# A change to a kernel

A Trainium2 kernel in Tile for eight cores. Each change is traced through the code before it is run; then its result is given, and at the end why.

## The inputs

From the reference program:

~~~python
kernel_name = 'mk_seq_postln_d1_jaxref_r8_4d3ddc'
~~~

The reference program's inputs, by name, type and shape, before any split over the cores:

~~~text
L0_attn_x: bfloat16 [16, 512, 128]
L0_attn_Wq: bfloat16 [128, 128]
L0_attn_Wk: bfloat16 [128, 128]
L0_attn_Wv: bfloat16 [128, 128]
L0_attn_Wo: bfloat16 [128, 128]
L0_attn_bo: bfloat16 [128]
L0_ffn_gamma: bfloat16 [128]
L0_ffn_beta: bfloat16 [128]
L0_ffn_Wg: bfloat16 [8, 128]
L0_ffn_W1: bfloat16 [8, 128, 512]
L0_ffn_b1: bfloat16 [8, 512]
L0_ffn_W2: bfloat16 [8, 512, 128]
L0_ffn_b2: bfloat16 [8, 128]
~~~

## The kernel

This version passes the check below.

~~~python
from contextlib import ExitStack
import ml_dtypes
import numpy as np
import concourse.bass as bass
import concourse.tile as tile
from concourse import mybir
from concourse.libnrt import (
    PhysicalAddress,
    get_dma_mask_from_physical,
    logical_to_physical_core_id,
)
BF = mybir.dt.bfloat16
F32 = mybir.dt.float32
ALU = mybir.AluOpType
ACT = mybir.ActivationFunctionType
AX = mybir.AxisListType
ET = mybir.EngineType
_N_CORES = 8
EPS = 1e-5
NB, S, D = 2, 512, 128
H, HD = 16, 8
E, F = 8, 512
def input_shard_spec():
    return {"L0_attn_x": (("core_a", "core_b", "hbm"), None, None)}
def _const_tables():
    p = np.arange(128)
    ident = np.eye(128, dtype=np.float32)
    maskv = (p[:, None] // 32 == np.arange(32)[None, :] // 8).astype(np.float32)
    tri = (np.arange(32)[None, :] >= p[:, None] % 32).astype(np.float32)
    maskk = np.repeat(((p[:, None] % 32) // 8 == np.arange(4)[None, :]), 32, axis=1).astype(np.float32)
    return np.concatenate([ident, maskk, maskv, tri], axis=1).astype(ml_dtypes.bfloat16)
UNITS = [[0]] + [[i, 16 - i] for i in range(1, 8)] + [[8]]
STEPS = [(kbs, pr) for kbs in UNITS for pr in range(2)]
SCALE = float(1.0 / np.sqrt(8.0))
def kernel(tc: tile.TileContext, ins: dict, outs: list) -> None:
    nc = tc.nc
    cbf_d = nc.inline_tensor(_const_tables(), name="cbf")
    with ExitStack() as ctx:
        _body(tc, nc, ctx, ins, outs[0], cbf_d)
def _body(tc, nc, ctx, ins, out, cbf_d):
    x = ins["L0_attn_x"]
    V, P, A, T = nc.vector, nc.gpsimd, nc.scalar, nc.tensor
    const = ctx.enter_context(tc.sbuf_pool(name="const", bufs=1))
    work = ctx.enter_context(tc.sbuf_pool(name="work", bufs=2))
    ptp = ctx.enter_context(tc.sbuf_pool(name="ptp", bufs=9))
    hp = ctx.enter_context(tc.sbuf_pool(name="hp", bufs=5))
    drp = ctx.enter_context(tc.tile_pool(name="drp", bufs=2, space=bass.MemoryType.DRAM))
    ps_m = ctx.enter_context(tc.psum_pool(name="ps_m", bufs=2))
    actx = ctx.enter_context(ExitStack())
    ps_sc = actx.enter_context(tc.psum_pool(name="ps_sc", bufs=2, reuse_waits="tile"))
    ps_nd = actx.enter_context(tc.psum_pool(name="ps_nd", bufs=1, reuse_waits="tile"))
    ctx.enter_context(tc.manual_schedule())
    x_sb = [const.tile([128, 4, D], BF, name=f"x_sb{b}") for b in range(NB)]
    cbf = const.tile([128, 320], BF, name="cbf_sb")
    wq = const.tile([128, 128], BF, name="wq")
    wk = const.tile([128, 128], BF, name="wk")
    wv = const.tile([128, 128], BF, name="wv")
    wo = const.tile([128, 128], BF, name="wo")
    nc.sync.dma_start(out=x_sb[0][:], in_=x[0].rearrange("(p t) d -> p t d", t=4))
    A.dma_start(out=cbf[:], in_=cbf_d[:])
    nc.sync.dma_start(out=wk[:], in_=ins["L0_attn_Wk"][:])
    A.dma_start(out=wq[:], in_=ins["L0_attn_Wq"][:])
    nc.sync.dma_start(out=wv[:], in_=ins["L0_attn_Wv"][:])
    nc.sync.dma_start(out=x_sb[1][:], in_=x[1].rearrange("(p t) d -> p t d", t=4))
    nc.sync.dma_start(out=wo[:], in_=ins["L0_attn_Wo"][:])
    ident = cbf[:, 0:128]
    maskk = cbf[:, 128:256].rearrange("p (j c) -> p j c", j=4)
    maskv = cbf[:, 256:288]
    tri = cbf[:, 288:320]
    dummy = const.tile([128, 512], BF, name="dummy")
    V.memset(dummy[:], 0.0)
    warm = const.tile([128, 1], F32, name="warm")
    V.memset(warm[:], 0.0)
    A.activation(warm[:], warm[:], ACT.Tanh)
    A.activation(warm[:], warm[:], ACT.Exp)
    nhalf = const.tile([128, 8], F32, name="nhalf")
    P.memset(nhalf[:], -0.5)
    bo_bc = const.tile([128, D], BF, name="bo_bc")
    P.dma_start(out=bo_bc[:], in_=ins["L0_attn_bo"][:].partition_broadcast(128))
    gam = const.tile([128, 1], BF, name="gam")
    bet = const.tile([128, 1], BF, name="bet")
    P.dma_start(out=gam[:], in_=ins["L0_ffn_gamma"][:].rearrange("(d o) -> d o", o=1))
    P.dma_start(out=bet[:], in_=ins["L0_ffn_beta"][:].rearrange("(d o) -> d o", o=1))
    wg = const.tile([8, 128], BF, name="wg")
    P.dma_start(out=wg[:], in_=ins["L0_ffn_Wg"][:])
    b1sb = const.tile([32, 128], BF, name="b1sb")
    P.dma_start(out=b1sb[:], in_=ins["L0_ffn_b1"].rearrange("e (c p) -> (e c) p", p=128))
    b2sb = const.tile([8, 128], BF, name="b2sb")
    P.dma_start(out=b2sb[:], in_=ins["L0_ffn_b2"][:])
    w1 = const.tile([128, E, F], BF, name="w1")
    w2 = const.tile([128, E, 4, D], BF, name="w2")
    for e in range(0, E, 2):
        nc.sync.dma_start(out=w1[:, e:e + 2, :], in_=ins["L0_ffn_W1"][e:e + 2].rearrange("e d f -> d e f"))
        nc.sync.dma_start(out=w2[:, e:e + 2], in_=ins["L0_ffn_W2"][e:e + 2].rearrange("e (c p) d -> p e c d", p=128))
    xb = [const.tile([128, 4, D], F32, name=f"xb{b}") for b in range(NB)]
    qt = [const.tile([128, S], BF, name=f"qt{b}") for b in range(NB)]
    xt = [const.tile([128, S], BF, name=f"xt{b}") for b in range(NB)]
    kbd = [const.tile([128, 16, 4, 32], BF, name=f"kbd{b}") for b in range(NB)]
    vbd = [const.tile([128, 16, 4, 32], BF, name=f"vbd{b}") for b in range(NB)]
    wgt = const.tile([128, 8], BF, name="wgt")
    b1t = const.tile([128, 32], F32, name="b1t")
    gt = [const.tile([128, 4, 8], F32, name=f"gt{b}") for b in range(NB)]
    x2 = [const.tile([128, 4, D], F32, name=f"x2{b}") for b in range(NB)]
    xnt = [const.tile([128, S], BF, name=f"xnt{b}") for b in range(NB)]
    acc = [const.tile([128, 4, D], F32, name=f"acc{b}") for b in range(NB)]
    attnT = [const.tile([128, 16, 32], BF, name=f"attnT{b}") for b in range(NB)]
    mine = [const.tile([128, 4, D], BF, name=f"mine{b}") for b in range(NB)]
    recv = [const.tile([128, _N_CORES, 4, D], BF, name=f"recv{b}") for b in range(NB)]
    def prep_small():
        t = ps_m.tile([128, 512], BF, name="misc")
        T.transpose(t[:, 0:8], wg[:], ident[0:8, 0:8])
        T.transpose(t[:, 8:40], b1sb[:], ident[0:32, 0:32])
        V.tensor_copy(out=wgt[:], in_=t[:, 0:8])
        V.tensor_copy(out=b1t[:], in_=t[:, 8:40])
    def prep_xt(b):
        t = ps_m.tile([128, 4, 128], BF, name="misc")
        for i in range(4):
            T.transpose(t[:, i], x_sb[b][:, i, :], ident)
        V.tensor_copy(out=xt[b][:].rearrange("d (p t) -> d t p", t=4), in_=t[:])
    kt = [const.tile([128, 16, 32], BF, name=f"kt{b}") for b in range(NB)]
    def evac(eng, o, i):
        if eng is A:
            A.copy(out=o, in_=i)
        else:
            eng.tensor_copy(out=o, in_=i)
    def prep_k(b, eng):
        t = ps_m.tile([128, 512], F32, name="misc")
        T.matmul(t[:], wk[:], xt[b][:], start=True, stop=True)
        evac(eng, kt[b][:].rearrange("p k c -> p (k c)"), t[:])
    def prep_kbd(b, k4, eng):
        eng.tensor_tensor(out=kbd[b][:, k4 * 4:k4 * 4 + 4], in0=kt[b][:, k4 * 4:k4 * 4 + 4].unsqueeze(2).to_broadcast([128, 4, 4, 32]),
                          in1=maskk.unsqueeze(1).to_broadcast([128, 4, 4, 32]), op=ALU.mult)
    def prep_q(b, eng):
        t = ps_m.tile([128, 512], F32, name="misc")
        T.matmul(t[:], wq[:], xt[b][:], start=True, stop=True)
        evac(eng, qt[b][:], t[:])
    def prep_v(b, k4):
        t = ps_m.tile([128, 512], F32, name="misc")
        for i in range(4):
            kb = k4 * 4 + i
            for j in range(4):
                T.matmul(t[32 * j:32 * j + 32, i * 128:(i + 1) * 128], xt[b][:, kb * 32:kb * 32 + 32], wv[:],
                         start=True, stop=True, skip_group_check=True)
        V.tensor_tensor(out=vbd[b][:, k4 * 4:k4 * 4 + 4].rearrange("p k g c -> p (k g) c"),
                        in0=t[:].rearrange("p (a c) -> p a c", c=32),
                        in1=maskv.unsqueeze(1).to_broadcast([128, 16, 32]), op=ALU.mult)
    sct, ptt, ndt = {}, {}, {}
    def wid(kbs):
        return sum(512 - 32 * kb for kb in kbs)
    def att_s(b, n):
        kbs, pr = STEPS[n]
        sc = ps_sc.tile([128, 2, 512], F32, name="sc")
        c0 = 0
        for kb in kbs:
            w = 512 - 32 * kb
            for gi in range(2):
                g = pr * 2 + gi
                T.matmul(sc[:, gi, c0:c0 + w], kbd[b][32 * g:32 * g + 32, kb].rearrange("p j c -> p (j c)"),
                         qt[b][32 * g:32 * g + 32, 32 * kb:512], start=True, stop=True)
            c0 += w
        pt = ptp.tile([128, 2, 512], BF, name="pt")
        A.activation(pt[:, :, 0:c0], sc[:, :, 0:c0], ACT.Exp, scale=SCALE)
        ptt[b, n] = pt
    def att_tri(b, n):
        kbs, pr = STEPS[n]
        pt = ptt[b, n]
        c0 = 0
        for kb in kbs:
            V.tensor_tensor(out=pt[:, :, c0:c0 + 32], in0=pt[:, :, c0:c0 + 32],
                            in1=tri.unsqueeze(1).to_broadcast([128, 2, 32]), op=ALU.mult)
            c0 += 512 - 32 * kb
    def att_pv(b, u):
        kbs = UNITS[u]
        pts = [ptt.pop((b, 2 * u + pr)) for pr in range(2)]
        if b not in ndt:
            ndt[b] = [ps_nd.tile([128, S], F32, name=f"nd{i}") for i in range(2)]
        if u and not (b == 0 and 3 <= u <= 6):
            for g in range(4):
                T.matmul(ndt[b][0][32 * g:32 * g + 32, 0:320], dummy[:, 0:32], dummy[:, 0:320], start=False, stop=False,
                         skip_group_check=True)
        c0 = 0
        for kb in kbs:
            w = 512 - 32 * kb
            for half in range(2):
                for g in range(4):
                    dn = half ^ (g // 2)
                    lhs = maskv if dn else vbd[b][:, kb, g, :]
                    T.matmul(ndt[b][dn][32 * g:32 * g + 32, 32 * kb:512], lhs, pts[g // 2][:, g % 2, c0:c0 + w],
                             start=kb == 0, stop=kb == 8, skip_group_check=True)
            c0 += w
    rect, att_t, scr = {}, {}, {}
    def att_norm(b):
        num, den = ndt[b]
        dt_ = work.tile([128, 16, 4, 8], F32, name="dent")
        rc = work.tile([128, 16, 4], F32, name="rc")
        rec = work.tile([128, S], F32, name="rec")
        at = work.tile([128, 16, 32], BF, name="at")
        scr[b] = drp.tile([128, S], BF, name="scr")
        V.transpose(dt_[:].rearrange("p k j d -> p (k j d)"), den[:])
        V.reciprocal(rc[:], dt_[:, :, :, 0])
        V.transpose(rec[:].rearrange("p (k j d) -> p k j d", j=4, d=8), rc[:].unsqueeze(3).to_broadcast([128, 16, 4, 8]))
        yield
        V.tensor_tensor(out=at[:].rearrange("p i q -> p q i"), in0=num[:].rearrange("p (q i) -> p q i", i=16),
                        in1=rec[:].rearrange("p (q i) -> p q i", i=16), op=ALU.mult)
        nc.sync.dma_start(out=scr[b][:], in_=at[:].rearrange("p i q -> p (i q)"))
        src = scr[b][:].rearrange("(h d) (q c) -> d q h c", d=8, c=32)
        for i in range(8):
            eng = P if i % 3 == 2 else nc.sync
            eng.dma_start(out=attnT[b][i::8], in_=src[i])
        yield
    xdone, accd = set(), set()
    phase = ["att"]
    def w(us):
        n = us / 0.93 if phase[0] == "att" else us * 1.5 / 0.571
        for _ in range(max(1, round(n))):
            yield
    def ffn_pre(b):
        pj = ps_m.tile([128, 4, D], F32, name="misc")
        av = attnT[b][:].rearrange("p h c -> p (h c)")
        for t in range(4):
            T.matmul(pj[:, t], av[:, t::4], wo[:], start=True, stop=True)
        z = work.tile([128, 4, D], F32, name="z")
        V.tensor_tensor(out=z[:], in0=pj[:], in1=xb[b][:], op=ALU.add)
        st = work.tile([128, 4, 6], F32, name="st")
        mv = work.tile([128, 4, 2], F32, name="mv")
        for i in range(4):
            V.bn_stats(st[:, i], z[:, i])
        for i in range(4):
            V.bn_aggr(mv[:, i], st[:, i])
        vv = work.tile([128, 2, 4], F32, name="vv")
        V.tensor_scalar(vv[:, 0], mv[:, :, 1], EPS, None, op0=ALU.add)
        V.tensor_scalar(vv[:, 1], mv[:, :, 1], 1.0 + EPS, EPS * EPS, op0=ALU.mult, op1=ALU.add)
        rr = work.tile([128, 2, 4], F32, name="rr")
        for k in (1, 0):
            P.tensor_tensor(out=rr[:, k], in0=vv[:, k], in1=nhalf[:, 0:4], op=ALU.pow)
        r1x2 = work.tile([128, 4], F32, name="r1x2")
        P.tensor_scalar(r1x2[:], rr[:, 0], 2.0, None, op0=ALU.mult)
        for i in range(4):
            P.tensor_scalar(x2[b][:, i], z[:, i], mv[:, i, 0:1], r1x2[:, i:i + 1], op0=ALU.subtract, op1=ALU.mult)
        yield from w(3.0)
        xh = work.tile([128, 4, D], BF, name="xh")
        for i in range(4):
            V.tensor_scalar(xh[:, i], z[:, i], mv[:, i, 0:1], rr[:, 1, i:i + 1], op0=ALU.subtract, op1=ALU.mult)
        yield from w(1.2)
        t = ps_m.tile([128, 512], BF, name="misc")
        for i in range(4):
            T.transpose(t[:, i * 128:(i + 1) * 128], xh[:, i, :], ident)
        V.tensor_scalar(xnt[b][:], t[:], gam[:], bet[:], op0=ALU.mult, op1=ALU.add)
        xdone.add(b)
        yield from w(1.2)
        lg = ps_m.tile([128, 4, 8], F32, name="misc")
        for i in range(4):
            T.matmul(lg[:, i], xnt[b][:, i * 128:(i + 1) * 128], wgt[:], start=True, stop=True)
        lgs = work.tile([128, 4, 8], F32, name="lgs")
        V.tensor_copy(out=lgs[:], in_=lg[:])
        m8 = work.tile([128, 4, 8], F32, name="m8")
        for i in range(4):
            V.max(m8[:, i], lgs[:, i])
        ex = work.tile([128, 4, 8], F32, name="ex")
        V.tensor_tensor(out=ex[:], in0=lgs[:], in1=m8[:, :, 0:1].to_broadcast([128, 4, 8]), op=ALU.subtract)
        msk = work.tile([128, 4, 8], F32, name="msk")
        V.tensor_tensor(out=msk[:], in0=lgs[:], in1=m8[:, :, 1:2].to_broadcast([128, 4, 8]), op=ALU.is_ge)
        yield from w(1.5)
        A.activation(ex[:], ex[:], ACT.Tanh, scale=0.5)
        yield from w(0.5)
        V.tensor_scalar(ex[:], ex[:], -1.0, 1.0, op0=ALU.mult, op1=ALU.add)
        V.reciprocal(ex[:], ex[:])
        V.tensor_scalar(ex[:], ex[:], 2.0, -1.0, op0=ALU.mult, op1=ALU.add)
        zs = work.tile([128, 4], F32, name="zs")
        V.tensor_reduce(zs[:], ex[:], axis=AX.X, op=ALU.add)
        V.tensor_tensor(out=ex[:], in0=ex[:], in1=msk[:], op=ALU.mult)
        ts = work.tile([128, 4], F32, name="ts")
        V.tensor_reduce(ts[:], ex[:], axis=AX.X, op=ALU.add)
        V.scalar_tensor_tensor(ts[:], zs[:], 1e-9, ts[:], op0=ALU.mult, op1=ALU.add)
        V.reciprocal(ts[:], ts[:])
        V.tensor_tensor(out=gt[b][:], in0=ex[:], in1=ts[:].unsqueeze(2).to_broadcast([128, 4, 8]), op=ALU.mult)
        gtb = work.tile([128, 4, 8], BF, name="gtb")
        V.tensor_copy(out=gtb[:], in_=gt[b][:])
        yield from w(2.6)
        t = ps_m.tile([128, 512], BF, name="misc")
        for i in range(4):
            T.transpose(t[0:8, i * 128:(i + 1) * 128], gtb[:, i, :], ident)
        gtt = work.tile([8, S], BF, name="gtt")
        V.tensor_copy(out=gtt[:], in_=t[0:8, :])
        yield from w(0.8)
        t = ps_m.tile([128, 4, D], F32, name="misc")
        for i in range(4):
            T.matmul(t[:, i], gtt[:, i * 128:(i + 1) * 128], b2sb[:], start=True, stop=True)
        V.tensor_tensor(out=acc[b][:], in0=t[:], in1=x2[b][:], op=ALU.add)
        accd.add(b)
        yield
    htt = {}
    def moe_up(b, e, c):
        if c == 0:
            htt[b, e] = hp.tile([128, 4, S], BF, name="ht")
        ht = htt[b, e]
        hps = mpool[0].tile([128, 512], F32, name="hps")
        T.matmul(hps[:], w1[:, e, c * 128:(c + 1) * 128], xnt[b][:], start=True, stop=True)
        A.activation(ht[:, c], hps[:], ACT.Gelu_apprx_tanh, bias=b1t[:, e * 4 + c:e * 4 + c + 1])
    yt = {}
    def moe_down(b, e, i, late=False):
        ht = htt[b, e]
        if i == 0:
            yt[0] = mpool[1].tile([128, 4, D], F32, name="y")
        y = yt[0]
        for c in range(4):
            T.matmul(y[:, i], ht[:, c, i * 128:(i + 1) * 128], w2[:, e, c], start=c == 0, stop=c == 3)
        if late:
            combine(b, e, y, (i,))
        elif i == 3:
            pend.append((b, e, y, range(4)))
    pend = []
    def combine(b, e, y, ks):
        for k in ks:
            V.scalar_tensor_tensor(acc[b][:, k], y[:, k], gt[b][:, k, e:e + 1], acc[b][:, k], op0=ALU.mult, op1=ALU.add)
    def flush():
        while pend and pend[0][0] in accd:
            combine(*pend.pop(0))
    def warmup(n, cols):
        for _ in range(n):
            T.matmul(wps[0][:, 0:cols], dummy[:, 0:128], dummy[:, 0:cols], start=True, stop=True, skip_group_check=True)
    def final_ln(b, lo=0, hi=4):
        n = hi - lo
        st = work.tile([128, 4, 6], F32, name="stf")
        mv = work.tile([128, 4, 2], F32, name="mvf")
        for i in range(lo, hi):
            V.bn_stats(st[:, i], acc[b][:, i])
        yield
        for i in range(lo, hi):
            V.bn_aggr(mv[:, i], st[:, i])
        v3 = work.tile([128, 4], F32, name="v3")
        V.tensor_scalar(v3[:, 0:n], mv[:, lo:hi, 1], EPS, None, op0=ALU.add)
        r3 = work.tile([128, 4], F32, name="r3")
        P.tensor_tensor(out=r3[:, 0:n], in0=v3[:, 0:n], in1=nhalf[:, 0:n], op=ALU.pow)
        yield
        yield
        yield
        for i in range(lo, hi):
            V.tensor_scalar(mine[b][:, i], acc[b][:, i], mv[:, i, 0:1], r3[:, i - lo:i - lo + 1], op0=ALU.subtract, op1=ALU.mult)
        yield
    def send(cc, b):
        recv_sem = cc.sems[b]
        for arm in tc.SwitchCoreId(engines=[ET.Pool, ET.SP], n=128):
            rank = arm.logical % 8
            root = logical_to_physical_core_id(arm.logical - rank, arm.node_id_4)
            ra = PhysicalAddress.from_phys(root, node_id=arm.node_id_4)
            if rank != 0:
                mask = get_dma_mask_from_physical(arm.pa.phys, root)
                cc.remote_dma(recv[b][:, rank], mine[b][:], remote_sem=recv_sem, pid=ra.pnc,
                              routing_id=ra.rid, dma_engine_mask=mask)
            else:
                if b == 0:
                    cc.wait_entry_barrier(synchronizes=[recv[0][:], recv[1][:]])
                o = out.rearrange("(r b) (p t) d -> b p r (t d)", b=NB, t=4)[b]
                nc.sync.dma_start(out=o[:, 0], in_=mine[b][:].rearrange("p t d -> p (t d)"))
                total = 0
                for r in range(1, 8):
                    src = logical_to_physical_core_id(arm.logical + r, arm.node_id_4)
                    total += bin(get_dma_mask_from_physical(src, root)).count("1")
                cc.wait_inc(recv_sem, total, acquire=[recv[b][:]])
                nc.sync.dma_start(out=o[:, 1:8], in_=recv[b][:, 1:8].rearrange("p r t d -> p r (t d)"))
    mpool = []
    order = [0, 3, 1, 2]
    def prep1():
        prep_small()
        yield
        prep_xt(1)
        yield
        prep_k(1, V)
        yield
        prep_q(1, V)
        for k4 in order:
            prep_kbd(1, k4, P)
        yield
        for k4 in order:
            yield from until(lambda: cur[0][1] % 2 == 1)
            prep_v(1, k4)
            yield
    def until(f):
        while not f():
            yield
    cur = [None]
    ndt[0] = [ps_nd.tile([128, S], F32, name=f"nd{i}") for i in range(2)]
    wps = [ndt[0][0]]
    warmup(6, 512)
    prep_xt(0)
    warmup(1, 512)
    tk = ps_m.tile([128, 16, 32], F32, name="misc")
    tkf = tk[:].rearrange("p k c -> p (k c)")
    T.matmul(tkf, wk[:], xt[0][:], start=True, stop=True)
    V.tensor_tensor(out=kbd[0][:, 0:4], in0=tk[:, 0:4].unsqueeze(2).to_broadcast([128, 4, 4, 32]),
                    in1=maskk.unsqueeze(1).to_broadcast([128, 4, 4, 32]), op=ALU.mult)
    prep_q(0, A)
    A.copy(out=kt[0][:].rearrange("p k c -> p (k c)"), in_=tkf)
    warmup(2, 512)
    for k4 in order[1:]:
        prep_kbd(0, k4, P)
    for b in range(NB):
        P.tensor_tensor(out=xb[b][:], in0=x_sb[b][:], in1=bo_bc[:].unsqueeze(1).to_broadcast([128, 4, D]), op=ALU.add)
    jobs = []
    def tick():
        for q in list(jobs):
            while q:
                try:
                    next(q[0])
                    break
                except StopIteration:
                    q.pop(0)
            if not q:
                jobs.remove(q)
    def idle(n):
        for _ in range(n):
            yield
    seq = [(b, n) for b in range(NB) for n in range(18)]
    vat = {0: 0, 3: 3, 5: 1, 7: 2}
    for idx, (b, n) in enumerate(seq):
        att_s(b, n)
        if b == 0 and n in vat:
            prep_v(0, vat[n])
        cur[0] = (b, n)
        if b == 0 and n in (1, 2):
            warmup(2, 512)
        if (b, n) == (0, 6):
            jobs.append([prep1()])
        tick()
        if idx:
            att_tri(*seq[idx - 1])
        if n % 2 == 1 and idx > 1:
            pb, pn = seq[idx - 2]
            if (b, n) not in ((1, 3), (1, 5)):
                att_pv(pb, pn // 2)
        if (b, n) == (1, 1):
            jobs.append([att_norm(0), idle(8), ffn_pre(0)])
        if b == 1 and n in (5, 6):
            att_pv(1, n - 5)
    att_tri(*seq[-1])
    att_pv(1, 8)
    for _ in att_norm(1):
        pass
    while 0 not in xdone:
        tick()
    actx.close()
    mpool.append(ctx.enter_context(tc.psum_pool(name="ps_h", bufs=4, reuse_waits="tile")))
    mpool.append(ctx.enter_context(tc.psum_pool(name="ps_y", bufs=2, reuse_waits="tile")))
    ups = [(b, e, c) for b in range(NB) for e in range(E) for c in range(4)]
    phase[0] = "moe"
    for _ in range(13):
        moe_up(*ups.pop(0))
        tick()
    jobs.append([idle(4), ffn_pre(1)])
    def moe(k):
        b, e, i = k // 32, (k // 4) % 8, k % 4
        while ups and 64 - len(ups) - k < max(6, 13 - k // 5):
            moe_up(*ups.pop(0))
        if i == 0:
            while len(pend) > 1:
                flush()
                if len(pend) > 1:
                    tick()
        moe_down(b, e, i, late=k >= 60)
        flush()
        if k == 34:
            jobs.append([final_ln(0)])
        tick()
        flush()
    for k in range(56):
        moe(k)
    with tc.collective(replica_groups=[list(range(8))], shared_outs=[recv[0][:], recv[1][:]], sems=2) as cc:
        send(cc, 0)
        for k in range(56, 64):
            moe(k)
        for _ in final_ln(1):
            pass
        send(cc, 1)
~~~

## The check

Each version is built for the chip and then run in the instruction-level simulator with its race detector on. The run must end, and the outputs must be finite and agree with the reference within bounds. A version can fail by a data race, a semaphore race, a deadlock, NaN or inf, wrong values, a read of memory that it has not written, or a refusal by the build. The simulator fills memory that was never written with NaN and refuses most reads of bytes that still belong to an earlier tile. Tile gives a tile its slot at its first write; tiles of one tag take their slots in the order in which the code first writes them, while other ready work may be reordered; a deadlock over slots is found when the kernel is built.

## Change 1, to the kernel above

~~~diff
--- before.py
+++ after.py
@@ -28,16 +28,22 @@
     maskv = (p[:, None] // 32 == np.arange(32)[None, :] // 8).astype(np.float32)
     tri = (np.arange(32)[None, :] >= p[:, None] % 32).astype(np.float32)
     maskk = np.repeat(((p[:, None] % 32) // 8 == np.arange(4)[None, :]), 32, axis=1).astype(np.float32)
-    return np.concatenate([ident, maskk, maskv, tri], axis=1).astype(ml_dtypes.bfloat16)
+    hsel = (p[:, None] // 8 == np.arange(16)[None, :]).astype(np.float32)
+    q = p[:, None, None] + 128 * np.arange(4)[None, :, None]
+    causal = np.where(np.arange(512)[None, None, :] <= q, 0.0, -1e30).astype(np.float32).reshape(128, 2048)
+    return np.concatenate([ident, maskk, maskv, tri, hsel], axis=1).astype(ml_dtypes.bfloat16), causal.astype(ml_dtypes.bfloat16)
 UNITS = [[0]] + [[i, 16 - i] for i in range(1, 8)] + [[8]]
 STEPS = [(kbs, pr) for kbs in UNITS for pr in range(2)]
 SCALE = float(1.0 / np.sqrt(8.0))
+SAFE = 75.0
 def kernel(tc: tile.TileContext, ins: dict, outs: list) -> None:
     nc = tc.nc
-    cbf_d = nc.inline_tensor(_const_tables(), name="cbf")
+    cbf_np, causal_np = _const_tables()
+    cbf_d = nc.inline_tensor(cbf_np, name="cbf")
+    causal_d = nc.inline_tensor(causal_np, name="causal")
     with ExitStack() as ctx:
-        _body(tc, nc, ctx, ins, outs[0], cbf_d)
-def _body(tc, nc, ctx, ins, out, cbf_d):
+        _body(tc, nc, ctx, ins, outs[0], cbf_d, causal_d)
+def _body(tc, nc, ctx, ins, out, cbf_d, causal_d):
     x = ins["L0_attn_x"]
     V, P, A, T = nc.vector, nc.gpsimd, nc.scalar, nc.tensor
     const = ctx.enter_context(tc.sbuf_pool(name="const", bufs=1))
@@ -51,7 +57,7 @@
     ps_nd = actx.enter_context(tc.psum_pool(name="ps_nd", bufs=1, reuse_waits="tile"))
     ctx.enter_context(tc.manual_schedule())
     x_sb = [const.tile([128, 4, D], BF, name=f"x_sb{b}") for b in range(NB)]
-    cbf = const.tile([128, 320], BF, name="cbf_sb")
+    cbf = const.tile([128, 336], BF, name="cbf_sb")
     wq = const.tile([128, 128], BF, name="wq")
     wk = const.tile([128, 128], BF, name="wk")
     wv = const.tile([128, 128], BF, name="wv")
@@ -67,12 +73,15 @@
     maskk = cbf[:, 128:256].rearrange("p (j c) -> p j c", j=4)
     maskv = cbf[:, 256:288]
     tri = cbf[:, 288:320]
+    hsel = cbf[:, 320:336]
     dummy = const.tile([128, 512], BF, name="dummy")
     V.memset(dummy[:], 0.0)
     warm = const.tile([128, 1], F32, name="warm")
     V.memset(warm[:], 0.0)
     A.activation(warm[:], warm[:], ACT.Tanh)
     A.activation(warm[:], warm[:], ACT.Exp)
+    hones = const.tile([16, 1], BF, name="hones")
+    V.memset(hones[:], 1.0)
     nhalf = const.tile([128, 8], F32, name="nhalf")
     P.memset(nhalf[:], -0.5)
     bo_bc = const.tile([128, D], BF, name="bo_bc")
@@ -210,6 +219,7 @@
         yield
     xdone, accd = set(), set()
     phase = ["att"]
+    guarded = []
     def w(us):
         n = us / 0.93 if phase[0] == "att" else us * 1.5 / 0.571
         for _ in range(max(1, round(n))):
@@ -247,6 +257,8 @@
             T.transpose(t[:, i * 128:(i + 1) * 128], xh[:, i, :], ident)
         V.tensor_scalar(xnt[b][:], t[:], gam[:], bet[:], op0=ALU.mult, op1=ALU.add)
         xdone.add(b)
+        while not guarded:
+            yield
         yield from w(1.2)
         lg = ps_m.tile([128, 4, 8], F32, name="misc")
         for i in range(4):
@@ -376,6 +388,70 @@
             yield from until(lambda: cur[0][1] % 2 == 1)
             prep_v(1, k4)
             yield
+    nrm = const.tile([16, NB, 2], F32, name="nrm")
+    def guard_norms(b):
+        for k, src in enumerate((qt[b][:], kt[b][:].rearrange("p k c -> p (k c)"))):
+            sq = work.tile([128, S], BF, name="sq")
+            P.tensor_tensor(out=sq[:], in0=src, in1=src, op=ALU.mult)
+            yield from w(2.5)
+            t = ps_m.tile([128, 512], F32, name="misc")
+            T.matmul(t[0:16, :], hsel, sq[:], start=True, stop=True)
+            V.tensor_reduce(nrm[:, b, k:k + 1], t[0:16, :], axis=AX.X, op=ALU.max)
+            yield
+    flag = const.tile([1, 1], mybir.dt.int32, name="flag")
+    def guard_flag():
+        safe = work.tile([16, NB], F32, name="safe")
+        safeb = work.tile([16, NB], BF, name="safeb")
+        V.tensor_tensor(out=safe[:], in0=nrm[:, :, 0], in1=nrm[:, :, 1], op=ALU.mult)
+        V.tensor_scalar(safeb[:], safe[:], float((SAFE / SCALE) ** 2), None, op0=ALU.is_le)
+        yield from w(1.0)
+        t = ps_m.tile([128, 512], F32, name="misc")
+        for b in range(NB):
+            T.matmul(t[0:1, 0:1], safeb[:, b:b + 1], hones[:], start=b == 0, stop=b == 1)
+        V.tensor_scalar(flag[:], t[0:1, 0:1], float(16 * NB) - 0.5, None, op0=ALU.is_lt)
+        yield
+    def exact_attention(b):
+        cm = xpool[0].tile([128, 4, S], BF, name="cm")
+        nc.sync.dma_start(out=cm[:].rearrange("p a k -> p (a k)"), in_=causal_d[:])
+        raw = drp.tile([H, S, HD], BF, name="raw")
+        vt = xpool[0].tile([128, 4, 128], BF, name="vt")
+        for kt_ in range(4):
+            t = ps_m.tile([128, 512], F32, name="misc")
+            T.matmul(t[:, 0:128], xt[b][:, kt_ * 128:(kt_ + 1) * 128], wv[:], start=True, stop=True)
+            V.tensor_copy(out=vt[:, kt_], in_=t[:, 0:128])
+        for qb in range(4):
+            ot = xpool[0].tile([128, H, HD], BF, name="ot")
+            for h in range(H):
+                g, j = h // 4, h % 4
+                sp = ps_sc.tile([128, 2, 512], F32, name="sc")
+                T.matmul(sp[:, 0].rearrange("p (k c) -> p k c", c=32), qt[b][32 * g:32 * g + 32, qb * 128:(qb + 1) * 128],
+                         kbd[b][32 * g:32 * g + 32, :, j, :], start=True, stop=True)
+                sm = xpool[0].tile([128, S], F32, name="sm")
+                V.scalar_tensor_tensor(sm[:], sp[:, 0], SCALE, cm[:, qb], op0=ALU.mult, op1=ALU.add)
+                nm = xpool[0].tile([128, 2], F32, name="nm")
+                V.tensor_reduce(nm[:, 0:1], sm[:], axis=AX.X, op=ALU.max)
+                V.tensor_scalar(nm[:, 0:1], nm[:, 0:1], -1.0, None, op0=ALU.mult)
+                pe = xpool[0].tile([128, S], BF, name="pe")
+                A.activation(pe[:], sm[:], ACT.Exp, bias=nm[:, 0:1])
+                V.tensor_reduce(nm[:, 1:2], pe[:], axis=AX.X, op=ALU.add)
+                V.reciprocal(nm[:, 1:2], nm[:, 1:2])
+                tp = ps_m.tile([128, 512], BF, name="misc")
+                for c in range(4):
+                    T.transpose(tp[:, c * 128:(c + 1) * 128], pe[:, c * 128:(c + 1) * 128], ident)
+                pts = xpool[0].tile([128, S], BF, name="pts")
+                V.tensor_copy(out=pts[:], in_=tp[:])
+                op = ps_m.tile([128, 512], F32, name="misc")
+                for c in range(4):
+                    T.matmul(op[:, 0:8], pts[:, c * 128:(c + 1) * 128], vt[:, c, h * 8:h * 8 + 8], start=c == 0, stop=c == 3)
+                V.tensor_scalar(ot[:, h], op[:, 0:8], nm[:, 1:2], None, op0=ALU.mult)
+            nc.sync.dma_start(out=raw[:, qb * 128:(qb + 1) * 128, :].rearrange("h q d -> q h d"), in_=ot[:])
+        rt = xpool[0].tile([128, 4, 128], BF, name="rt")
+        nc.sync.dma_start(out=rt[:], in_=raw[:].rearrange("h q d -> (h q d)").rearrange("(t p c) -> p t c", p=128, c=128))
+        tp = ps_m.tile([128, 512], BF, name="misc")
+        for t in range(4):
+            T.transpose(tp[:, t * 128:(t + 1) * 128], rt[:, t, :], ident)
+        V.tensor_copy(out=attnT[b][:].rearrange("p h c -> p (h c)"), in_=tp[:])
+    xpool = [ctx.enter_context(tc.sbuf_pool(name="xpool", bufs=1))]
     def until(f):
         while not f():
             yield
@@ -431,6 +507,10 @@
                 att_pv(pb, pn // 2)
         if (b, n) == (1, 1):
             jobs.append([att_norm(0), idle(8), ffn_pre(0)])
+        if (b, n) == (0, 9):
+            jobs.append([guard_norms(0)])
+        if (b, n) == (1, 1):
+            jobs.append([guard_norms(1), guard_flag()])
         if b == 1 and n in (5, 6):
             att_pv(1, n - 5)
     att_tri(*seq[-1])
@@ -439,6 +519,15 @@
         pass
     while 0 not in xdone:
         tick()
+    rflag = nc.values_load(flag[0:1, 0:1], min_val=0, max_val=1)
+    with tc.If(rflag > 0):
+        for b in range(NB):
+            exact_attention(b)
+        xdone.discard(0)
+        redo = ffn_pre(0)
+        while 0 not in xdone:
+            next(redo)
+    guarded.append(True)
     actx.close()
     mpool.append(ctx.enter_context(tc.psum_pool(name="ps_h", bufs=4, reuse_waits="tile")))
     mpool.append(ctx.enter_context(tc.psum_pool(name="ps_y", bufs=2, reuse_waits="tile")))
~~~

### Trace

1. The diff, in order.
 - `_const_tables` adds `hsel` (128×16) and a second table `causal` (128×2048).
 - `SAFE` is new, and `causal_d` is passed through.
 - `cbf` grows to 336 columns, and `hones` [16,1] is memset by V.
 - `ffn_pre` waits in `while not guarded: yield` after `xdone.add(b)`.
 - `guard_norms`, `guard_flag` and `exact_attention` are new, with tiles `nrm`, `flag`, tags `sq`, `safe`, `safeb`, DRAM tag `raw`, tags `misc` and `sc`, and an SBUF pool `xpool` (bufs=1).
 - Two job lists are appended in the attention loop.
 - `values_load` and a `tc.If` come before `actx.close()`.

2. Tables. The old parts total 128+128+32+32 = 320 columns, and `hsel` makes 336, matching `cbf`. `A.dma_start(out=cbf[:], in_=cbf_d[:])` therefore writes all of `hsel = cbf[:, 320:336]`. `causal` broadcasts (128,4,1) against (1,1,512) to (128,4,512), reshaped to 2048 columns. The DMA view of `cm` is also 128×2048 bf16, so nothing is cast.

3. Space. `xpool` holds `cm` 4096, `vt` 1024, `ot` 256, `sm` 2048, `nm` 8, `pe` 1024, `pts` 1024 and `rt` 1024 bytes, about 10.5 KB. `sq` adds 2 KB. The large existing tiles (`recv` 16 KB, `w1` and `w2` 8 KB each) leave a wide margin to the roughly 208 KiB that the Trainium skill's SBUF page calls usable. PSUM gains no tag: 2 `misc`, 4 `sc` and 2 `nd` banks still make 8.

4. Are the guard jobs finished before `values_load`? In phase "att", `w(2.5)` is round(2.69) = 3 yields and `w(1.0)` is 1. The list is appended after `tick()` at (1,1), so its first tick is (1,2). Ticks 1 and 5 write `sq`, ticks 4 and 8 do the matmul and maximum, tick 9 enters `guard_flag`, and tick 10, at (1,11), writes `flag`. `guard_norms(0)` runs from (0,10) to (1,0). All four `nrm` columns precede the product, and `flag` is traced before the load.

5. Are the sources written? `qt[0]` comes from `prep_q(0, A)` and `kt[0]` from the whole-tile `A.copy`, both before the loop. `kt[1]` and `qt[1]` come from `prep1`, started at (0,6) and past those steps by about (0,9). All precede their reads, and Tile puts in the waits from the access history.

6. Legality of the guard. P multiplies SBUF by SBUF; GpSimd never sees PSUM. The matmul has `hsel` [128,16] as lhsT and `sq` [128,512], giving 16×512 fp32, one bank. V reads one PSUM input. The flag matmul takes `safeb[:, b:b+1]` [16,1] and `hones` [16,1], K=16, with start at b=0 and stop at b=1 on one element. The sum is 32 when all heads are safe; 32 < 31.5 is false, so the flag is 0. The bound is Cauchy-Schwarz, `qn*kn <= (SAFE/SCALE)**2`, coherent. `flag` is int32 in SBUF.

7. Can the extra `misc` users starve the two slots? Each guard step writes its tile and reads it on V before the generator yields, so no `misc` tile is held over a tick. `sq` is held for three ticks, but one at a time with two slots. No cycle is visible.

8. Where does `ffn_pre(0)` stand at the If? `att_norm(0)` takes ticks 1–2, `idle(8)` 3–10, `ffn_pre` starts at 11, resumes at 14 for `xh`, and at 15 reaches `xdone.add`, at (1,16). It then spins on `guarded`. The only later reads are `xnt[0]`, `x2[0]` and constants; no `work` tile lives across the If. `redo` rewrites exactly `x2[0]` and `xnt[0]`, then stops at the same point because `guarded` is empty. With an untaken branch the earlier bytes remain valid.

9. Does the branch build correctly? `kbd[b][32*g:32*g+32, :, j, :]` is [32,16,32], the output view is [128,16,32], and `qt` begins at the same partition 32g. Columns run kb*32+c, the natural key order, because `xt` is laid out as `(p t)`. `pe` is transposed bf16 into a bf16 `misc` tile, as the PSUM page requires of transposes. `pts` [k,q] with `vt[:, c, h*8:h*8+8]` gives 128×8. The sums go to fp32. `scalar_tensor_tensor` has only one PSUM input. Two `misc` tiles alternate with prompt reads, and bufs=1 tags in `xpool` are reused only after their last readers in program order.

10. Does `attnT` keep its layout? The normal path puts value (h, s, d) at partition 8*(s%16)+d, free (h, s//16). In `raw`, the flat index is h*4096+s*8+d, that is row h*32+s//16, column (s%16)*8+d. `rt` reads rows as t*128+p, and its transpose puts column c on partitions and row t*128+p on free. The two agree. The `raw` write and read go through one DRAM tile, so Tile orders them.

11. After the If, does the delayed `ffn_pre(0)` break MoE slots? Phase "moe" gives `w(1.2)`=3, `w(1.5)`=4, `w(0.5)`=1, `w(2.6)`=7, `w(0.8)`=2. `lg` falls on tick 4, tanh on 8, and `accd.add(0)` on tick 18. Thirteen ticks belong to the initial `moe_up` calls, so this is near k=4. Expert 0's `y` is pending from k=3, expert 1's uses the second slot from k=4, and the first flush follows k=4's tick. A third `y` at k=8 finds a slot released; the `while len(pend) > 1` loop would also tick. `ffn_pre(1)` starts on tick 18 too, after `ffn_pre(0)` in the list, so the two hardly overlap.

12. `actx.close()` follows the If, so `sc` is still open when the branch writes it. `xpool` belongs to SBUF and does not lie over the closing PSUM pools. Pools `ps_h` and `ps_y` take the freed banks, with waits left to Tile. How the builder joins an If with `manual_schedule` is not printed; `tc.If` schedules its body as one unit, and `SwitchCoreId` already branches in this context.

13. Weighing: no fault follows from the printed lines. The riskiest new access is the conditional rewrite of `x2[0]`, `xnt[0]` and `attnT` beside the paused generator; `while not guarded: yield`, with `guarded.append(True)` after the If, closes it. The remaining doubt is the branch's build. A pass is expected.

Verdict before the run: it passes the check (chance of passing: 73 in 100).

### Result

The version passed the check.

## Why change 1 passed

A near version read memory that it had not written, or went out of bounds:

~~~text
concourse.bass_interp.WorkerFailure: Worker process crashed during simulation: 1 (exit code 1), 2 (exit code 1), 3 (exit code 1), 4 (exit code 1), 5 (exit code 1), 6 (exit code 1), 7 (exit code 1), 8 (exit code 1)
Worker 1 raised RuntimeError: Attempt to read data for sbuf tensor flag_194 (id: 54) accessed memory that's uninitialized
(The other workers' errors are in this exception's `raised`, and on stderr.)
~~~

From that version to this one:

~~~diff
--- before.py
+++ after.py
@@ -508,6 +508,8 @@
         if (b, n) == (1, 1):
             jobs.append([att_norm(0), idle(8), ffn_pre(0)])
-        if (b, n) == (1, 6):
-            jobs.append([guard_norms(0), guard_norms(1), guard_flag()])
+        if (b, n) == (0, 9):
+            jobs.append([guard_norms(0)])
+        if (b, n) == (1, 1):
+            jobs.append([guard_norms(1), guard_flag()])
         if b == 1 and n in (5, 6):
             att_pv(1, n - 5)
~~~

The most breakable point is `rflag = nc.values_load(flag[0:1, 0:1], min_val=0, max_val=1)`. It reads `flag` wherever the trace has reached, while `flag` is written only when `tick()` has advanced a generator far enough. The loop before it, `while 0 not in xdone: tick()`, waits for `ffn_pre(0)`, not for `guard_flag`.

Each `guard_norms` needs 8 ticks and `guard_flag` writes on its second. In the near version all three sat in one queue appended at (1,6), so at the phase "att" pace the write was due on tick 18, and later still once the phase became "moe". Only (1,7) to (1,17), 11 ticks, remained. `xdone` already held 0 from (1,16), so the extra loop added none. The load was emitted ahead of the write, and the message names exactly that tile: `sbuf tensor flag_194` "accessed memory that's uninitialized".

In the passing version `guard_norms(0)` runs from (0,10), with its last write at (0,17). `guard_norms(1)` runs from (1,2) to (1,9), and `flag` is written at (1,11), six ticks before the loop ends. Rule, from the code and the message: Tile tracks accesses in the order the code emits them, so a read emitted before the write has nothing to wait for.

On a chip. No chip run of this version is shown, and a pass in the simulator leaves that open.

The trace in hindsight. The forecast was right. Step 4 decided it: the write of `flag` on tick 10, at (1,11), recounts correctly. Step 13 ranks the rewrite of `x2[0]` and `xnt[0]` as riskiest, whereas the near run failed at `flag`, which step 4 had already closed. The pass settles the doubt in step 12 that an If builds under `manual_schedule`, and the slot question of step 11. It does not show that steps 9 and 10 give right values inside the If: nothing printed says the branch was taken, so its arithmetic counts as not run. Step 12 rested on builder behaviour that is not printed.

To carry over. Where a tile is written by a generator advanced by ticks and read by straight-line code, count the ticks from the append to the write and compare them with those left before the read; a drain loop that waits on another job's condition does not cover it.
